# A change to a kernel

A Trainium2 kernel in Tile for eight cores. Each change is traced through the code before it is run; then its result is given, and at the end why.

## The inputs

From the reference program:

~~~python
kernel_name = 'mk_decoder_preln_d1_seqx_r8_8889a7'
~~~

The reference program's inputs, by name, type and shape, before any split over the cores:

~~~text
x: bfloat16 [8, 256, 256]
ctx_2048: bfloat16 [8, 1601, 256]
L0_attn_Wq: bfloat16 [256, 2048]
L0_attn_Wk: bfloat16 [256, 512]
L0_attn_Wv: bfloat16 [256, 512]
L0_attn_Wo: bfloat16 [2048, 256]
L0_xattn_q_w: bfloat16 [256, 256]
L0_xattn_q_b: bfloat16 [256]
L0_xattn_k_w: bfloat16 [256, 256]
L0_xattn_k_b: bfloat16 [256]
L0_xattn_v_w: bfloat16 [256, 256]
L0_xattn_v_b: bfloat16 [256]
L0_xattn_k_img_w: bfloat16 [256, 256]
L0_xattn_k_img_b: bfloat16 [256]
L0_xattn_v_img_w: bfloat16 [256, 256]
L0_xattn_v_img_b: bfloat16 [256]
L0_xattn_o_w: bfloat16 [256, 256]
L0_xattn_o_b: bfloat16 [256]
L0_xattn_norm_q_w: bfloat16 [256]
L0_xattn_norm_k_w: bfloat16 [256]
L0_xattn_norm_k_img_w: bfloat16 [256]
L0_ffn_Wr: bfloat16 [256, 8]
L0_ffn_Wg: bfloat16 [8, 256, 256]
L0_ffn_Wu: bfloat16 [8, 256, 256]
L0_ffn_Wd: bfloat16 [8, 256, 256]
~~~

## The kernel

This version passes the check below.

~~~python
from concourse import mybir
from concourse.masks import make_identity
F32 = mybir.dt.float32
BF16 = mybir.dt.bfloat16
I32 = mybir.dt.int32
ACTF = mybir.ActivationFunctionType
ALU = mybir.AluOpType
AX = mybir.AxisListType
CORES = ("core_a", "core_b", "hbm")
N_CTX = 1601
NT = 13
D = 256
def input_shard_spec():
    return {"x": (CORES, None, None), "ctx_2048": (CORES, None, None)}
def rows_of(t):
    return min(128, N_CTX - t * 128)
def interleave(main, fill, per):
    acc = 0.0
    for _ in main:
        acc += per
        while acc >= 1.0:
            acc -= 1.0
            next(fill, None)
    for _ in fill:
        pass
def kernel(tc, ins, outs):
    nc = tc.nc
    out = outs[0]
    V, S, T, G = nc.vector, nc.scalar, nc.tensor, nc.gpsimd
    with (
        tc.sbuf_pool(name="w", bufs=1) as wp,
        tc.sbuf_pool(name="t", bufs=2) as tp,
        tc.psum_pool(name="ps", bufs=1) as pp,
    ):
        def W(shape, dt, name):
            return wp.tile(shape, dt, name=name, tag=name)
        def TMP(shape, dt, tag, bufs=None):
            return tp.tile(shape, dt, name=tag, tag=tag, bufs=bufs)
        NB = {"mm": 3, "s": 2, "acc": 1}
        def PS(shape, dt=F32, tag="mm"):
            return pp.tile(shape, dt, name="ps_" + tag, tag=tag, bufs=NB[tag])
        with tc.block(schedule_with_timeline_sim=True):
            def wload(eng, name, shape, src):
                t = W(shape, BF16, name)
                eng.dma_start(out=t[:], in_=src)
                return t
            x_in = [wload(nc.sync, "x_in0", [128, D], ins["x"][0, 0:128])]
            x_in.append(wload(nc.sync, "x_in1", [128, D], ins["x"][0, 128:256]))
            wk = wload(nc.scalar, "wk", [128, 2, 512], ins["L0_attn_Wk"][:, :].rearrange("(c p) n -> p c n", p=128))
            wq = W([128, 2, 2048], BF16, "wq")
            wq_r = ins["L0_attn_Wq"][:, :].rearrange("(c p) n -> p c n", p=128)
            xw = {}
            def load_xw(eng, nm):
                xw[nm] = wload(eng, "xw_" + nm, [128, 2, D], ins[f"L0_xattn_{nm}_w"][:, :].rearrange("(c p) n -> p c n", p=128))
            nc.sync.dma_start(out=wq[:, :, 0:1024], in_=wq_r[:, :, 0:1024])
            nc.scalar.dma_start(out=wq[:, :, 1024:2048], in_=wq_r[:, :, 1024:2048])
            wv = wload(nc.sync, "wv", [128, 2, 512], ins["L0_attn_Wv"][:, :].rearrange("(c p) n -> p c n", p=128))
            load_xw(nc.scalar, "k_img")
            load_xw(nc.scalar, "q")
            wo = W([128, 16, D], BF16, "wo")
            wo_r = ins["L0_attn_Wo"][:, :].rearrange("(h p) n -> p h n", p=128)
            nc.sync.dma_start(out=wo[:, 0:8], in_=wo_r[:, 0:8])
            load_xw(nc.scalar, "k")
            ctx = W([128, NT, D], BF16, "ctx")
            ctx_img = ins["ctx_2048"][0, 0:256].rearrange("(t p) d -> p t d", p=128)
            ctx_txt = ins["ctx_2048"][0, 257:1537].rearrange("(t p) d -> p t d", p=128)
            nc.sync.dma_start(out=ctx[:, 0:2, :], in_=ctx_img)
            nc.sync.dma_start(out=wo[:, 8:16], in_=wo_r[:, 8:16])
            nc.sync.dma_start(out=ctx[0:64, 12, :], in_=ins["ctx_2048"][0, 1537:1601])
            nc.sync.dma_start(out=ctx[64:65, 12, :], in_=ins["ctx_2048"][0, 256:257])
            pcol_b, pcol = {}, {}
            for nm in ("k_img_b", "norm_k_img_w", "k_b", "norm_k_w", "norm_q_w"):
                pcol_b[nm] = wload(nc.sync, "pb_" + nm, [128, 2], ins["L0_xattn_" + nm][:].rearrange("(c p) -> p c", p=128))
            load_xw(nc.sync, "v_img")
            load_xw(nc.sync, "v")
            nc.sync.dma_start(out=ctx[:, 2:6, :], in_=ctx_txt[:, 0:4])
            nc.sync.dma_start(out=ctx[:, 6:12, :], in_=ctx_txt[:, 4:10])
            load_xw(nc.sync, "o")
            mw = {}
            for nm in ("Wg", "Wu", "Wd"):
                mw[nm] = wload(nc.sync, "mw_" + nm, [128, 8, 2, D], ins["L0_ffn_" + nm][:, :, :].rearrange("e (c p) f -> p e c f", p=128))
            ident = W([128, 128], BF16, "ident")
            make_identity(nc, ident[:])
            ones = W([128, 128], BF16, "ones")
            G.memset(ones[:], 1.0)
            mk0 = W([128, 2, 64], BF16, "mk0")
            G.memset(mk0[:], 0.0)
            G.affine_select(out=mk0[:, 0], in_=mk0[:, 0], pattern=[[1, 64]], base=0, channel_multiplier=-1, compare_op=ALU.is_ge, fill=-1e30)
            G.affine_select(out=mk0[:, 1], in_=mk0[:, 1], pattern=[[-1, 64]], base=-1, channel_multiplier=1, compare_op=ALU.is_ge, fill=-1e30)
            G.affine_select(out=mk0[:, 1], in_=mk0[:, 1], pattern=[[1, 64]], base=64, channel_multiplier=-1, compare_op=ALU.is_ge, fill=-1e30)
            mk1 = W([128, 64], BF16, "mk1")
            G.affine_select(out=mk1[:], in_=ones[:, 0:64], pattern=[[-1, 64]], base=-1, channel_multiplier=1, compare_op=ALU.is_ge, fill=0.0)
            G.affine_select(out=mk1[:], in_=mk1[:], pattern=[[1, 64]], base=64, channel_multiplier=-1, compare_op=ALU.is_ge, fill=0.0)
            vw = W([128, 3, 4, 129], BF16, "vw")
            G.memset(vw[:, :, :, 128:129], 1.0)
            brow = {}
            for nm in ("q", "o"):
                brow[nm] = W([128, D], BF16, "br_" + nm)
                G.memset(brow[nm][:], 0.0)
                G.dma_start(out=brow[nm][0:1, :], in_=ins[f"L0_xattn_{nm}_b"][:].unsqueeze(0))
            vcol = [wload(G, "vc_" + nm, [128, 2], ins[f"L0_xattn_{nm}_b"][:].rearrange("(c p) -> p c", p=128)) for nm in ("v_img", "v")]
            wr = wload(G, "wr", [128, 2, 8], ins["L0_ffn_Wr"][:, :].rearrange("(c p) e -> p c e", p=128))
            onesrow = W([128, 128], BF16, "onesrow")
            G.memset(onesrow[:], 0.0)
            for r in (0, 32, 64):
                G.memset(onesrow[r : r + 1, :], 1.0)
            pz = [W([128, 1152], BF16, f"pz{i}") for i in range(2)]
            for t in pz:
                G.memset(t[:].bitcast(F32), 0.0)
            for nm in pcol_b:
                pcol[nm] = W([128, 2], F32, "pf_" + nm)
                G.tensor_copy(out=pcol[nm][:], in_=pcol_b[nm][:])
            for nm in ("k_img", "k"):
                pcol[nm + "_bw"] = W([128, 2], F32, f"bw_{nm}")
                G.tensor_tensor(out=pcol[nm + "_bw"][:], in0=pcol[nm + "_b"][:], in1=pcol[f"norm_{nm}_w"][:], op=ALU.mult)
            wq4 = W([128, 2], F32, "wq4")
            G.tensor_scalar(out=wq4[:], in0=pcol["norm_q_w"][:], scalar1=0.25, scalar2=None, op0=ALU.mult)
            hm = W([128, 8, 128], BF16, "hm")
            G.memset(hm[:], 1.0)
            G.affine_select(out=hm[:], in_=hm[:], pattern=[[-16, 8], [0, 128]], base=0, channel_multiplier=1, compare_op=ALU.is_ge, fill=0.0)
            G.affine_select(out=hm[:], in_=hm[:], pattern=[[16, 8], [0, 128]], base=15, channel_multiplier=-1, compare_op=ALU.is_ge, fill=0.0)
            vbl = W([128, 2, 2, 128], BF16, "vbl")
            G.memset(vbl[:].bitcast(F32), 0.0)
            for i in range(2):
                for col in (32, 64):
                    G.tensor_copy(out=vbl[:, i, :, col : col + 1], in_=vcol[i][:].unsqueeze(2))
            vaug = W([128, NT, 16, 17], BF16, "vaug")
            G.memset(vaug[:, :, :, 16:17], 1.0)
            neghalf = W([128, 4], F32, "neghalf")
            G.memset(neghalf[:], -0.5)
            def rsqrt(v, n, tag):
                y = TMP([128, n], F32, tag + "_y")
                gate["pow"] = G.tensor_tensor(out=y[:], in0=v, in1=neghalf[:, 0:n], op=ALU.pow).ins
                return y
            def rsqrt_v(v256, tag):
                y = TMP([128, 1], F32, tag + "_y")
                z = TMP([128, 1], F32, tag + "_z")
                a = TMP([128, 1], F32, tag + "_a")
                V.tensor_scalar(out=y[:].bitcast(I32), in0=v256.bitcast(I32), scalar1=-0.5, scalar2=float(0x5F3759DF), op0=ALU.mult, op1=ALU.add)
                src = y
                for k, dst in ((3.0, z), (12.0, y)):
                    V.scalar_tensor_tensor(out=a[:], in0=src[:], scalar=v256, in1=src[:], op0=ALU.mult, op1=ALU.mult)
                    V.scalar_tensor_tensor(out=dst[:], in0=a[:], scalar=-k, in1=src[:], op0=ALU.add, op1=ALU.mult)
                    src = dst
                return y
            def ln_stats(src, mv, st_tag):
                st = TMP([128, 6], F32, st_tag)
                V.bn_stats(out=st[:], in_=src)
                V.bn_aggr(out=mv, in_=st[:])
            def ln_apply(src, mean, r, dst, tag, ptag="mm", eng="v"):
                xn = TMP([128, D], BF16, tag + "_xn")
                i = V.tensor_scalar(out=xn[:], in0=src, scalar1=mean, scalar2=r, op0=ALU.subtract, op1=ALU.mult)
                gate["xn"] = i.ins
                pt = PS([128, 2, 128], BF16, tag=ptag)
                for c in range(2):
                    T.transpose(out=pt[:, c, :], in_=xn[:, c * 128 : (c + 1) * 128], identity=ident[:])
                (S.copy if eng == "s" else V.tensor_copy)(out=dst, in_=pt[:])
            def layernorm_T(src, dst, tag, ptag="mm", eng="v"):
                mv = TMP([128, 2], F32, tag + "_mv")
                ln_stats(src, mv[:], tag + "_st")
                v = TMP([128, 1], F32, tag + "_v")
                if tag == "ln1":
                    V.tensor_scalar(out=v[:], in0=mv[:, 1:2], scalar1=1e-5, scalar2=256.0, op0=ALU.add, op1=ALU.mult)
                    r = rsqrt_v(v[:], tag)
                else:
                    V.tensor_scalar(out=v[:], in0=mv[:, 1:2], scalar1=1e-5, scalar2=None, op0=ALU.add)
                    r = rsqrt(v[:], 1, tag)
                ln_apply(src, mv[:, 0:1], r[:], dst, tag, ptag, eng)
            def warm(n, cols=512):
                p = PS([128, 512], tag="acc")
                dummy(p[:, 0:cols], n, wz[:, 0:cols])
            def dummy(dst, n, rhs):
                for i in range(n):
                    T.matmul(out=dst, lhsT=wz[:, 0:128], rhs=rhs, start=True, stop=True, skip_group_check=True)
            wz = W([128, 512], BF16, "wz")
            V.memset(wz[:], 0.0)
            warm(4)
            s0 = [PS([128, 2, 4, 128], tag="s") for _ in range(2)]
            for s_ in s0:
                for k2 in range(2):
                    T.matmul(out=s_[:, k2], lhsT=ident[:], rhs=mk0[:].rearrange("p b q -> p (b q)").unsqueeze(1).to_broadcast([128, 4, 128]), start=True, stop=False)
            zrec = W([128, 2, 48], F32, "zrec")
            x1 = W([128, 2, D], F32, "x1")
            xnT = W([128, 2, 256], BF16, "xnT")
            qT = W([128, 16, 256], BF16, "qT")
            kTw = W([128, 4, 256], BF16, "kTw")
            attnT = W([128, 2, 16, 128], BF16, "attnT")
            gate = {"dve": None}
            layernorm_T(x_in[0][:], xnT[:, :, 0:128], "ln1", "acc")
            with tc.issue_after(gate["xn"]):
                layernorm_T(x_in[1][:], xnT[:, :, 128:256], "ln1", "mm", "s")
            def win_attn1():
                def scores(kv):
                    s = PS([128, 2, 4, 64])
                    for b in range(2):
                        k0 = 64 * (1 + b)
                        T.matmul(out=s[:, b], lhsT=kTw[:, kv, k0 : k0 + 128], rhs=qT[:, 4 * kv : 4 * kv + 4, 64 * (2 + b) : 64 * (3 + b)], start=True, stop=True)
                    pr = pz[kv % 2]
                    live = pr[:].rearrange("p (b x) -> p b x", b=2)[:, :, 0:512].rearrange("p b (h q) -> p b h q", q=128)[:, :, :, 0:64]
                    S.activation(out=live, in_=s[:], func=ACTF.Exp, scale=1.0 / 128)
                    for b in range(2):
                        V.tensor_tensor(out=live[:, b], in0=live[:, b], in1=mk1[:].unsqueeze(1).to_broadcast([128, 4, 64]), op=ALU.mult)
                    return pr
                def values(kv, pr):
                    on = TMP([128, 4, 128], BF16, "won")
                    for hh in range(2):
                        o = PS([128, 2, 129])
                        for i in range(2):
                            h = 2 * hh + i
                            for b in range(2):
                                T.matmul(out=o[:, i, :], lhsT=pr[:, 512 * b + 128 * h : 512 * b + 128 * h + 128], rhs=vw[:, 1 + b, kv, :], start=b == 0, stop=b == 1)
                        rec = zrec[:, 1, 4 * kv + 2 * hh : 4 * kv + 2 * hh + 2].unsqueeze(2)
                        V.reciprocal(out=rec, in_=o[:, :, 128:129])
                        V.tensor_tensor(out=on[:, 2 * hh : 2 * hh + 2, :], in0=o[:, :, 0:128], in1=rec.to_broadcast([128, 2, 128]), op=ALU.mult)
                        yield
                    tr = PS([128, 4, 128], BF16)
                    for h in range(4):
                        T.transpose(out=tr[:, h, :], in_=on[:, h, :], identity=ident[:])
                    V.tensor_copy(out=attnT[:, 1, 4 * kv : 4 * kv + 4, :], in_=tr[:])
                    yield
                prs = [scores(0)]
                yield
                for kv in range(4):
                    if kv < 3:
                        prs.append(scores(kv + 1))
                        yield
                    yield from values(kv, prs[kv])
                y = PS([128, D])
                for h in range(16):
                    T.matmul(out=y[:], lhsT=attnT[:, 1, h, :], rhs=wo[:, h, :], start=h == 0, stop=h == 15)
                    if h % 4 == 3:
                        yield
                V.tensor_tensor(out=x1[:, 1, :], in0=y[:], in1=x_in[1][:], op=ALU.add)
                yield
            def win_attn0():
                p = PS([128, 4, 128], tag="acc")
                for kv in range(4):
                    for c in range(2):
                        T.matmul(out=p[:, kv, :], lhsT=wk[:, c, kv * 128 : (kv + 1) * 128], rhs=xnT[:, c, 0:128], start=c == 0, stop=c == 1)
                S.copy(out=kTw[:, :, 0:128], in_=p[:])
                for hb in range(4):
                    p = PS([128, 4, 128], tag="mm" if hb < 3 else "acc")
                    for j in range(4):
                        h = 4 * hb + j
                        for c in range(2):
                            T.matmul(out=p[:, j, :], lhsT=wq[:, c, h * 128 : (h + 1) * 128], rhs=xnT[:, c, 0:128], start=c == 0, stop=c == 1)
                    (S.copy if hb % 2 == 0 else V.tensor_copy)(out=qT[:, 4 * hb : 4 * hb + 4, 0:128], in_=p[:])
                prs = []
                for kk in range(2):
                    s = s0[kk]
                    for k2 in range(2):
                        kv = 2 * kk + k2
                        T.matmul(out=s[:, k2], lhsT=kTw[:, kv, 0:128], rhs=qT[:, 4 * kv : 4 * kv + 4, 0:128], start=False, stop=True)
                    pr = TMP([128, 2, 4, 128], BF16, "wp0")
                    S.activation(out=pr[:], in_=s[:], func=ACTF.Exp, scale=1.0 / 128)
                    prs.append(pr)
                    if kk == 0:
                        p = PS([128, 512], tag="acc")
                        for c in range(2):
                            T.matmul(out=p[:], lhsT=xnT[:, c, 0:128], rhs=wv[:, c, :], start=c == 0, stop=c == 1)
                        V.tensor_copy(out=vw[:, 0, :, 0:128], in_=p[:].rearrange("p (k d) -> p k d", k=4))
                transpose_w("k_img", "v")
                transpose_w("q")
                transpose_w("k")
                for kv in range(4):
                    pr = prs[kv // 2][:, kv % 2]
                    o = PS([128, 2, 512], tag="s")
                    ov = o[:, :, 0:258].rearrange("p a (i d) -> p a i d", d=129)
                    for h in range(4):
                        i = T.matmul(out=ov[:, h // 2, h % 2, :], lhsT=pr[:, h], rhs=vw[:, 0, kv, :], start=True, stop=True)
                    if kv == 3:
                        gate["pe"] = i.ins
                    rec = zrec[:, 0, 4 * kv : 4 * kv + 4].rearrange("p (a i) -> p a i", a=2).unsqueeze(3)
                    V.reciprocal(out=rec, in_=ov[:, :, :, 128:129])
                    on = TMP([128, 4, 128], BF16, "won0")
                    gate["dve"] = V.tensor_tensor(out=on[:].rearrange("p (a i) d -> p a i d", a=2), in0=ov[:, :, :, 0:128], in1=rec.to_broadcast([128, 2, 2, 128]), op=ALU.mult).ins
                    tr = PS([128, 4, 128], BF16)
                    for h in range(4):
                        T.transpose(out=tr[:, h, :], in_=on[:, h, :], identity=ident[:])
                    S.copy(out=attnT[:, 0, 4 * kv : 4 * kv + 4, :], in_=tr[:])
                y = PS([128, D], tag="acc")
                for h in range(16):
                    T.matmul(out=y[:], lhsT=attnT[:, 0, h, :], rhs=wo[:, h, :], start=h == 0, stop=h == 15)
                V.tensor_tensor(out=x1[:, 0, :], in0=y[:], in1=x_in[0][:], op=ALU.add)
            wT = {}
            ctxT = W([128, 2, NT * 128], BF16, "ctxT")
            kT = W([128, 2, NT * 128], BF16, "kT")
            ksq = W([128, 2, NT * 128], BF16, "ksq")
            rks = {}
            woP = W([128, 2, D], BF16, "woP")
            def transpose_w(nm, eng="s"):
                dst = W([128, 2, D], BF16, "wT_" + nm)
                pt = PS([128, 2, D], BF16)
                for c in range(2):
                    for o in range(2):
                        T.transpose(out=pt[:, c, o * 128 : (o + 1) * 128], in_=xw[nm][:, o, c * 128 : (c + 1) * 128], identity=ident[:])
                (S.copy if eng == "s" else V.tensor_copy)(out=dst[:], in_=pt[:])
                wT[nm] = dst
            def ctx_T(t0, n, eng="v"):
                pt = PS([128, 2, 512], BF16)
                w = min(n * 128, N_CTX - t0 * 128)
                for c in range(2):
                    for i in range(n):
                        r = rows_of(t0 + i)
                        T.transpose(out=pt[:, c, i * 128 : i * 128 + r], in_=ctx[:r, t0 + i, c * 128 : (c + 1) * 128], identity=ident[:r, :r])
                (S.copy if eng == "s" else V.tensor_copy)(out=ctxT[:, :, t0 * 128 : t0 * 128 + w], in_=pt[:, :, 0:w])
            def k_cols(a, b, nm, eng="v"):
                bias, wn = pcol[nm + "_b"], pcol[f"norm_{nm}_w"]
                for m in range(2):
                    p = PS([128, 512])
                    for c in range(2):
                        T.matmul(out=p[:, 0 : b - a], lhsT=wT[nm][:, c, m * 128 : (m + 1) * 128], rhs=ctxT[:, c, a:b], start=c == 0, stop=c == 1)
                    k, sq, ps = kT[:, m, a:b], ksq[:, m, a:b], p[:, 0 : b - a]
                    if eng == "v":
                        kb = TMP([128, 512], BF16, "kb")[:, 0 : b - a]
                        V.tensor_scalar(out=kb, in0=ps, scalar1=bias[:, m : m + 1], scalar2=None, op0=ALU.add)
                        V.tensor_tensor(out=sq, in0=kb, in1=kb, op=ALU.mult)
                        V.tensor_scalar(out=k, in0=kb, scalar1=wn[:, m : m + 1], scalar2=None, op0=ALU.mult)
                    else:
                        S.activation(out=k, in_=ps, func=ACTF.Identity, scale=wn[:, m : m + 1], bias=pcol[nm + "_bw"][:, m : m + 1])
                        S.activation(out=sq, in_=ps, func=ACTF.Square, bias=bias[:, m : m + 1])
            def k_norm(ts):
                n = len(ts)
                p = PS([128, NT])
                for i, t in enumerate(ts):
                    r = rows_of(t)
                    for m in range(2):
                        T.matmul(out=p[:r, i : i + 1], lhsT=ksq[:, m, t * 128 : t * 128 + r], rhs=ones[:, 0:1], start=m == 0, stop=m == 1)
                sq = W([128, n], F32, f"ssq{ts[0]}")
                f = n - (ts[-1] == NT - 1)
                if f < n:
                    V.memset(sq[:], 1.0)
                    V.tensor_scalar(out=sq[:65, f:n], in0=p[:65, f:n], scalar1=1.0 / 256, scalar2=1e-6, op0=ALU.mult, op1=ALU.add)
                V.tensor_scalar(out=sq[:, 0:f], in0=p[:, 0:f], scalar1=1.0 / 256, scalar2=1e-6, op0=ALU.mult, op1=ALU.add)
                r = rsqrt(sq[:], n, f"rk{ts[0]}")
                for i, t in enumerate(ts):
                    rks[t] = r[:, i : i + 1]
            def v_tile(t, eng="v"):
                p = PS([128, D])
                parts = [(0, rows_of(t), "v_img" if t < 2 else "v")] if t < NT - 1 else [(0, 64, "v"), (64, 65, "v_img")]
                for a, b, nm in parts:
                    for c in range(2):
                        T.matmul(out=p[a:b], lhsT=ctxT[:, c, t * 128 + a : t * 128 + b], rhs=wT[nm][:, c, :], start=c == 0, stop=c == 1)
                r = rows_of(t)
                (S.copy if eng == "s" else V.tensor_copy)(out=vaug[:r, t, :, 0:16], in_=p[:r].rearrange("p (h d) -> p h d", d=16))
            def ctx_first():
                ctx_T(0, 2)
                ctx_T(12, 1)
                yield
                k_cols(0, 256, "k_img", "s")
                yield
                k_cols(1536, 1600, "k", "s")
                k_cols(1600, 1601, "k_img", "s")
                yield
            def win1_proj():
                tok = slice(128, 256)
                p = PS([128, 2, 512], tag="s")
                pk = p[:, 0].rearrange("p (k t) -> p k t", k=4)
                for kv in range(4):
                    for c in range(2):
                        T.matmul(out=pk[:, kv, :], lhsT=wk[:, c, kv * 128 : (kv + 1) * 128], rhs=xnT[:, c, tok], start=c == 0, stop=c == 1)
                S.copy(out=kTw[:, :, tok], in_=pk)
                q = PS([128, 2, 512], tag="s")
                for vi, dst in ((1, p[:, 1]), (2, q[:, 0])):
                    for c in range(2):
                        T.matmul(out=dst, lhsT=xnT[:, c, 64 * vi : 64 * vi + 128], rhs=wv[:, c, :], start=c == 0, stop=c == 1)
                    S.copy(out=vw[:, vi, :, 0:128], in_=dst.rearrange("p (k d) -> p k d", k=4))
                yield
                p = PS([128, 2, 512], tag="s")
                for hb, dst in enumerate((q[:, 1], p[:, 0], p[:, 1], None)):
                    if hb == 3:
                        dst = PS([128, 2, 512], tag="s")[:, 0]
                    dst = dst.rearrange("p (j t) -> p j t", j=4)
                    for j in range(4):
                        h = 4 * hb + j
                        for c in range(2):
                            T.matmul(out=dst[:, j, :], lhsT=wq[:, c, h * 128 : (h + 1) * 128], rhs=xnT[:, c, tok], start=c == 0, stop=c == 1)
                    S.copy(out=qT[:, 4 * hb : 4 * hb + 4, tok], in_=dst)
                yield
            def ctx_second():
                transpose_w("v_img", "v")
                transpose_w("v", "v")
                yield
                for t in (0, 1):
                    v_tile(t)
                    yield
                v_tile(12)
                yield
                ctx_T(2, 4)
                yield
                k_cols(256, 768, "k")
                yield
                k_norm((2, 3, 4, 5))
                yield
            def ctx_rest():
                for t in (2, 3):
                    v_tile(t)
                    yield
                ctx_T(6, 4)
                yield
                k_cols(768, 1280, "k")
                yield
                k_norm((6, 7, 8, 9))
                yield
                for t in range(4, 8):
                    v_tile(t)
                    yield
                ctx_T(10, 2)
                yield
                k_cols(1280, 1536, "k")
                yield
                k_norm((10, 11))
                yield
                for t in range(8, 12):
                    v_tile(t)
                    yield
                pt = PS([128, 2, D], BF16)
                for c in range(2):
                    for o in range(2):
                        T.transpose(out=pt[:, c, o * 128 : (o + 1) * 128], in_=xw["o"][:, o, c * 128 : (c + 1) * 128], identity=ident[:])
                V.tensor_copy(out=woP[:], in_=pt[:])
                yield
                p = PS([128, D])
                for i in range(2):
                    for c in range(2):
                        T.matmul(out=p[:], lhsT=vbl[:, i, c, :], rhs=woP[:, c, :], start=i + c == 0, stop=i + c == 2)
                for r in (32, 64):
                    V.tensor_copy(out=brow["o"][r : r + 1, :], in_=p[r : r + 1])
                V.tensor_tensor(out=brow["o"][64:65, :], in0=p[64:65], in1=brow["o"][64:65, :], op=ALU.subtract)
                yield
            x2 = W([128, 2, D], F32, "x2")
            def feature_major(ob, nm):
                pt = PS([128, 2, 128], BF16)
                for c in range(2):
                    T.transpose(out=pt[:, c, :], in_=ob[:, 8 * c : 8 * c + 8, :].rearrange("p h d -> p (h d)"), identity=ident[:])
                oT = TMP([128, 2, 128], BF16, nm)
                V.tensor_copy(out=oT[:], in_=pt[:])
                return oT
            def o_proj(g, os):
                y = PS([128, D])
                T.matmul(out=y[:], lhsT=onesrow[:], rhs=brow["o"][:], start=True, stop=False)
                for i, o in enumerate(os):
                    for c in range(2):
                        T.matmul(out=y[:], lhsT=o[:, c, :], rhs=woP[:, c, :], start=False, stop=c == 1 and o is os[-1])
                V.tensor_tensor(out=x2[:, g, :], in0=y[:], in1=x1[:, g, :], op=ALU.add)
            def q_head(g, tag):
                xt = TMP([128, 2, 128], BF16, "xn2T")
                layernorm_T(x1[:, g, :], xt[:], "ln2", tag)
                p = PS([128, D], tag=tag)
                T.matmul(out=p[:], lhsT=onesrow[:], rhs=brow["q"][:], start=True, stop=False)
                for c in range(2):
                    T.matmul(out=p[:], lhsT=xt[:, c, :], rhs=wT["q"][:, c, :], start=False, stop=c == 1)
                if g == 0:
                    dummy(PS([128, 512], tag="s")[:, 0:256], 8, xt[:])
                sq = TMP([128, D], F32, "qsq")
                qs = TMP([128, 1], F32, "qss")
                S.activation(out=sq[:], in_=p[:], func=ACTF.Square, accum_out=qs[:])
                V.tensor_scalar(out=qs[:], in0=qs[:], scalar1=1.0 / 256, scalar2=1e-6, op0=ALU.mult, op1=ALU.add)
                rq = rsqrt(qs[:], 1, "rq")
                gate["rq"] = gate["pow"]
                qn = TMP([128, D], BF16, "qn")
                V.tensor_scalar(out=qn[:], in0=p[:], scalar1=rq[:], scalar2=None, op0=ALU.mult)
                pt = PS([128, 2, 128], BF16, tag=tag)
                for c in range(2):
                    T.transpose(out=pt[:, c, :], in_=qn[:, c * 128 : (c + 1) * 128], identity=ident[:])
                qs_ = TMP([128, 2, 128], BF16, "qs_")
                qp = TMP([128, 2, 8, 128], BF16, "qp")
                for c in range(2):
                    V.tensor_scalar(out=qs_[:, c, :], in0=pt[:, c, :], scalar1=wq4[:, c : c + 1], scalar2=None, op0=ALU.mult)
                    for a, b in ((0, 4), (4, 8)) if c == 0 else ((0, 8),):
                        V.tensor_tensor(out=qp[:, c, a:b], in0=hm[:, a:b], in1=qs_[:, c, :].unsqueeze(1).to_broadcast([128, b - a, 128]), op=ALU.mult)
                return qp
            def xattn(g):
                qp = q_head(g, "acc" if g == 0 else "mm")
                yield
                st = {}
                def finish(nm):
                    acc = st["acc"]
                    k = 16 if nm == "oiT" else 32
                    rec = zrec[:, g, k : k + 16].unsqueeze(2)
                    V.reciprocal(out=rec, in_=acc[:, :, 16:17])
                    ob = TMP([128, 16, 16], BF16, "ob")
                    V.tensor_tensor(out=ob[:], in0=acc[:, :, 0:16], in1=rec.to_broadcast([128, 16, 16]), op=ALU.mult)
                    return feature_major(ob, nm)
                def av(vt, lo, hi, pr, c, first, last):
                    if first and c == 0:
                        st["acc"] = PS([128, 16, 17], tag="acc")
                    for j in range(8):
                        h = 8 * c + j
                        T.matmul(
                            out=st["acc"][:, h, :],
                            lhsT=pr[lo:hi, j, :],
                            rhs=vaug[lo:hi, vt, h, :],
                            start=first and h == 0,
                            stop=last,
                            skip_group_check=True,
                        )
                def av_steps(t, half, prs):
                    if t == NT - 1:
                        av(t, 64, 65, prs[t, half], half, False, True)
                        if half == 1:
                            st["oi"] = finish("oiT")
                            for hf in range(2):
                                av(t, 0, 64, prs[t, hf], hf, True, False)
                    else:
                        av(t, 0, 128, prs[t, half], half, t == 0, t == NT - 2)
                units = [(t, half) for t in (0, 1, NT - 1, *range(2, NT - 1)) for half in range(2)]
                prs = {}
                for u, (t, c) in enumerate(units):
                    rows = rows_of(t)
                    s = PS([128, 8, 128], tag="s")
                    for b in range(2):
                        gate["score"] = T.matmul(out=s[:rows, 4 * b : 4 * b + 4, :], lhsT=kT[:, c, t * 128 : t * 128 + rows], rhs=qp[:, c, 4 * b : 4 * b + 4, :], start=True, stop=True).ins
                    pr = TMP([128, 8, 128], BF16, "pr", bufs=6)
                    prs[t, c] = pr
                    S.activation(out=pr[:rows], in_=s[:rows], func=ACTF.Exp, scale=rks[t][:rows])
                    if u >= 2:
                        av_steps(*units[u - 2], prs)
                    yield
                for u in (-2, -1):
                    av_steps(*units[u], prs)
                if g == 1:
                    p = PS([128, 512], tag="s")
                    dummy(p[:], 3, prs[units[-1]][:, 0:4, :])
                ot = finish("otT")
                o_proj(g, [st["oi"], ot])
                if g == 1:
                    S.activation(out=TMP([128, 1], F32, "pre")[:], in_=prs[units[-1]][:, 0, 0:1], func=ACTF.Silu)
                    dummy(p[:, 0:256], 20, ot[:])
                yield
            o_sb0 = W([128, D + 2], BF16, "o_sb0")
            G.memset(o_sb0[:, D : D + 2], 0.0)
            o_sb1 = W([128, D], BF16, "o_sb1")
            def moe(g):
                last = g == 1
                xt = TMP([128, 2, 128], BF16, "xn3T")
                layernorm_T(x2[:, g, :], xt[:], "ln3")
                yield
                p = PS([128, 8])
                for c in range(2):
                    T.matmul(out=p[:], lhsT=xt[:, c, :], rhs=wr[:, c, :], start=c == 0, stop=c == 1)
                lg = TMP([128, 8], F32, "lg")
                V.tensor_copy(out=lg[:], in_=p[:])
                m8 = TMP([128, 8], F32, "m8")
                V.max(out=m8[:], in_=lg[:])
                th = TMP([128, 2], F32, "rth")
                V.tensor_tensor(out=th[:, 0:1], in0=m8[:, 0:1], in1=m8[:, 1:2], op=ALU.subtract)
                S.activation(out=th[:, 0:1], in_=th[:, 0:1], func=ACTF.Tanh, scale=0.5)
                V.tensor_scalar(out=th[:, 1:2], in0=th[:, 0:1], scalar1=-0.5, scalar2=0.5, op0=ALU.mult, op1=ALU.add)
                wa = TMP([128, 8], F32, "wa")
                w8 = TMP([128, 8], F32, "w8")
                V.tensor_scalar(out=wa[:], in0=lg[:], scalar1=m8[:, 0:1], scalar2=th[:, 0:1], op0=ALU.is_ge, op1=ALU.mult)
                V.tensor_scalar(out=w8[:], in0=lg[:], scalar1=m8[:, 1:2], scalar2=th[:, 1:2], op0=ALU.is_ge, op1=ALU.mult)
                V.tensor_tensor(out=w8[:], in0=w8[:], in1=wa[:], op=ALU.add)
                if not last:
                    V.tensor_scalar(out=w8[:], in0=w8[:], scalar1=0.5, scalar2=None, op0=ALU.mult)
                yield
                acc = x2[:, g, :]
                if last:
                    def gate_up(e):
                        p = PS([128, 2, 2, 2, 128], tag="s")
                        for i in range(2):
                            for u, nm_ in enumerate(("Wg", "Wu")):
                                for f in range(2):
                                    for c in range(2):
                                        T.matmul(out=p[:, i, u, f, :], lhsT=mw[nm_][:, e + i, c, f * 128 : (f + 1) * 128], rhs=xt[:, c, :], start=c == 0, stop=c == 1)
                        return p
                    def hidden(p, single):
                        gs = TMP([128, 2, 2, 128], BF16, "gs2")
                        hh = TMP([128, 2, 2, 128], BF16, "hh2")
                        for sl in (slice(0, 1), slice(1, 2)) if single else (slice(0, 2),):
                            S.activation(out=gs[:, sl], in_=p[:, sl, 0], func=ACTF.Silu)
                            V.tensor_tensor(out=hh[:, sl], in0=p[:, sl, 1], in1=gs[:, sl], op=ALU.mult)
                        return hh
                    def down(e, hh):
                        y = PS([128, 2, D])
                        for i in range(2):
                            for f in range(2):
                                T.matmul(out=y[:, i], lhsT=hh[:, i, f, :], rhs=mw["Wd"][:, e + i, f, :], start=f == 0, stop=f == 1)
                        for i in range(2):
                            V.scalar_tensor_tensor(out=(o_sb1[:] if e + i == 7 else acc), in0=y[:, i], scalar=w8[:, e + i : e + i + 1], in1=acc, op0=ALU.mult, op1=ALU.add)
                    ps = [gate_up(0), gate_up(2)]
                    for e in (0, 2, 4, 6):
                        hh = hidden(ps[e // 2], e in (0, 6))
                        down(e, hh)
                        if e < 4:
                            ps.append(gate_up(e + 4))
                    yield
                    return
                for e in range(8):
                    p = PS([128, 2, 2, 128])
                    for u, nm_ in enumerate(("Wg", "Wu")):
                        for f in range(2):
                            for c in range(2):
                                T.matmul(out=p[:, u, f, :], lhsT=mw[nm_][:, e, c, f * 128 : (f + 1) * 128], rhs=xt[:, c, :], start=c == 0, stop=c == 1)
                    gs = TMP([128, 2, 128], BF16, "gs")
                    th = TMP([128, 2, 128], BF16, "th")
                    S.activation(out=th[:], in_=p[:, 0], func=ACTF.Tanh, scale=0.5)
                    V.scalar_tensor_tensor(out=gs[:], in0=th[:], scalar=1.0, in1=p[:, 0], op0=ALU.add, op1=ALU.mult)
                    hh = TMP([128, 2, 128], BF16, "hh")
                    V.tensor_tensor(out=hh[:], in0=p[:, 1], in1=gs[:], op=ALU.mult)
                    yield
                    y = PS([128, D])
                    for f in range(2):
                        T.matmul(out=y[:], lhsT=hh[:, f, :], rhs=mw["Wd"][:, e, f, :], start=f == 0, stop=f == 1)
                    V.scalar_tensor_tensor(out=(o_sb0[:, 0:D] if e == 7 else acc), in0=y[:], scalar=w8[:, e : e + 1], in1=acc, op0=ALU.mult, op1=ALU.add)
                    yield
            SAFE_LO, SAFE_HI = 1e-30, 1e20
            def unsafe(g):
                ok = TMP([128, 48], F32, "ok")
                V.tensor_scalar(out=ok[:], in0=zrec[:, g], scalar1=SAFE_LO, scalar2=None, op0=ALU.is_ge)
                V.scalar_tensor_tensor(out=ok[:], in0=zrec[:, g], scalar=SAFE_HI, in1=ok[:], op0=ALU.is_le, op1=ALU.mult)
                cnt = TMP([128, 1], F32, "okn")
                V.tensor_reduce(out=cnt[:], in_=ok[:], axis=AX.X, op=ALU.add)
                cb = TMP([128, 1], BF16, "okb")
                V.tensor_copy(out=cb[:], in_=cnt[:])
                p = PS([128, 1])
                T.matmul(out=p[0:1], lhsT=cb[:], rhs=ones[:, 0:1], start=True, stop=True)
                bad = o_sb0[0:1, D : D + 1] if g == 0 else W([1, 1], I32, "bad1")[:]
                if g == 0:
                    V.tensor_scalar(out=bad, in0=p[0:1], scalar1=128.0 * 48, scalar2=None, op0=ALU.is_lt)
                else:
                    V.scalar_tensor_tensor(out=bad, in0=p[0:1], scalar=128.0 * 48, in1=o_sb0[0:1, D : D + 1], op0=ALU.is_lt, op1=ALU.max)
                return bad
            def flag_of(bad, engines=mybir.ALL_ENGINES):
                return nc.values_load(bad, engines=engines, min_val=0, max_val=1, skip_runtime_bounds_check_because="a comparison result")
            def neg_max(s_, tag):
                m = TMP([128, 1], F32, tag)
                V.tensor_reduce(out=m[:], in_=s_, axis=AX.X, op=ALU.max)
                return m
            def slow_window(g):
                tok = slice(128 * g, 128 * g + 128)
                nk = 128 * (g + 1)
                for h in range(16):
                    kv = h // 4
                    p = PS([128, 256])
                    T.matmul(out=p[:, 0:nk], lhsT=qT[:, h, tok], rhs=kTw[:, kv, 0:nk], start=True, stop=True)
                    s_ = TMP([128, 256], F32, "sl_s")[:, 0:nk]
                    V.tensor_scalar(out=s_, in0=p[:, 0:nk], scalar1=1.0 / 128, scalar2=None, op0=ALU.mult)
                    G.affine_select(out=s_, in_=s_, pattern=[[-1, nk]], base=128 * g, channel_multiplier=1, compare_op=ALU.is_ge, fill=-3e38)
                    G.affine_select(out=s_, in_=s_, pattern=[[1, nk]], base=63 - 128 * g, channel_multiplier=-1, compare_op=ALU.is_ge, fill=-3e38)
                    m = neg_max(s_, "sl_m")
                    V.tensor_scalar(out=m[:], in0=m[:], scalar1=-1.0, scalar2=None, op0=ALU.mult)
                    pr = TMP([128, 256], BF16, "sl_p")
                    z = TMP([128, 1], F32, "sl_z")
                    S.activation(out=pr[:, 0:nk], in_=s_, func=ACTF.Exp, bias=m[:], accum_out=z[:])
                    V.reciprocal(out=z[:], in_=z[:])
                    pt = PS([128, 2, 128], BF16)
                    prT = TMP([128, 2, 128], BF16, "sl_pT")
                    for i in range(g + 1):
                        T.transpose(out=pt[:, i, :], in_=pr[:, 128 * i : 128 * i + 128], identity=ident[:])
                    V.tensor_copy(out=prT[:, 0 : g + 1], in_=pt[:, 0 : g + 1])
                    o = PS([128, 128])
                    for i in range(g + 1):
                        T.matmul(out=o[:], lhsT=prT[:, i, :], rhs=vw[:, 2 * i, kv, 0:128], start=i == 0, stop=i == g)
                    on = TMP([128, 128], BF16, "sl_on")
                    V.tensor_scalar(out=on[:], in0=o[:], scalar1=z[:], scalar2=None, op0=ALU.mult)
                    pt = PS([128, 128], BF16)
                    T.transpose(out=pt[:], in_=on[:], identity=ident[:])
                    V.tensor_copy(out=attnT[:, g, h, :], in_=pt[:])
                y = PS([128, D])
                for h in range(16):
                    T.matmul(out=y[:], lhsT=attnT[:, g, h, :], rhs=wo[:, h, :], start=h == 0, stop=h == 15)
                V.tensor_tensor(out=x1[:, g, :], in0=y[:], in1=x_in[g][:], op=ALU.add)
            def slow_cross(g):
                qp = q_head(g, "mm")
                rkb = ctxT[:].rearrange("p c k -> p (c k)").bitcast(F32)
                idf = TMP([128, 128], F32, "sl_id", bufs=1)
                V.tensor_copy(out=idf[:], in_=ident[:])
                onf = TMP([128, 128], F32, "sl_one", bufs=1)
                V.memset(onf[:], 1.0)
                for t in range(NT):
                    r = rows_of(t)
                    dg = TMP([128, 128], F32, "sl_dg")
                    V.tensor_scalar(out=dg[:r, 0:r], in0=idf[:r, 0:r], scalar1=rks[t][:r], scalar2=None, op0=ALU.mult)
                    p = PS([128, 128])
                    T.matmul(out=p[:, 0:r], lhsT=onf[:r, :], rhs=dg[:r, 0:r], start=True, stop=True)
                    V.tensor_copy(out=rkb[:, t * 128 : t * 128 + r], in_=p[:, 0:r])
                of = TMP([128, 16, 16], F32, "sl_o", bufs=1)
                for h in range(16):
                    c, j = h // 8, h % 8
                    s_ = ctx[:].rearrange("p t d -> p (t d)").bitcast(F32)
                    for a in range(0, N_CTX, 512):
                        b = min(a + 512, N_CTX)
                        p = PS([128, 512])
                        T.matmul(out=p[:, 0 : b - a], lhsT=qp[:, c, j, :], rhs=kT[:, c, a:b], start=True, stop=True)
                        V.tensor_tensor(out=s_[:, a:b], in0=p[:, 0 : b - a], in1=rkb[:, a:b], op=ALU.mult)
                    mi = neg_max(s_[:, 0:256], "sl_m")
                    V.tensor_tensor(out=mi[:], in0=mi[:], in1=s_[:, 1600:1601], op=ALU.max)
                    mt = neg_max(s_[:, 256:1600], "sl_mt")
                    for m in (mi, mt):
                        V.tensor_scalar(out=m[:], in0=m[:], scalar1=-1.0, scalar2=None, op0=ALU.mult)
                    pr = ksq[:, 0]
                    z = TMP([128, 3], F32, "sl_xz")
                    for k, (a, b, m) in enumerate(((0, 256, mi), (1600, 1601, mi), (256, 1600, mt))):
                        S.activation(out=pr[:, a:b], in_=s_[:, a:b], func=ACTF.Exp, bias=m[:], accum_out=z[:, k : k + 1])
                    V.tensor_tensor(out=z[:, 0:1], in0=z[:, 0:1], in1=z[:, 1:2], op=ALU.add)
                    V.reciprocal(out=z[:], in_=z[:])
                    prT = ksq[:, 1].rearrange("p (t q) -> p t q", q=128)
                    for t0 in range(0, NT, 4):
                        pt = PS([128, 4, 128], BF16)
                        n = min(4, NT - t0)
                        r = rows_of(t0 + n - 1)
                        for i in range(n):
                            ri = rows_of(t0 + i)
                            T.transpose(out=pt[:ri, i, :], in_=pr[:, (t0 + i) * 128 : (t0 + i) * 128 + ri], identity=ident[:])
                        V.tensor_copy(out=prT[:r, t0 : t0 + n, :], in_=pt[:r, 0:n, :])
                    L = NT - 1
                    o = PS([128, 16])
                    for k, (t, a, b) in enumerate(((0, 0, 128), (1, 0, 128), (L, 64, 65))):
                        T.matmul(out=o[:], lhsT=prT[a:b, t, :], rhs=vaug[a:b, t, h, 0:16], start=k == 0, stop=k == 2)
                    V.tensor_scalar(out=of[:, h, :], in0=o[:], scalar1=z[:, 0:1], scalar2=None, op0=ALU.mult)
                    o = PS([128, 16])
                    for t in range(2, NT):
                        b = 128 if t < L else 64
                        T.matmul(out=o[:], lhsT=prT[0:b, t, :], rhs=vaug[0:b, t, h, 0:16], start=t == 2, stop=t == L)
                    V.scalar_tensor_tensor(out=of[:, h, :], in0=o[:], scalar=z[:, 2:3], in1=of[:, h, :], op0=ALU.mult, op1=ALU.add)
                ob = TMP([128, 16, 16], BF16, "ob")
                V.tensor_copy(out=ob[:], in_=of[:])
                o_proj(g, [feature_major(ob, "otT")])
            every = [W([128, 8, D + 2 * (g == 0)], BF16, f"every{g}") for g in range(2)]
            any0 = W([1, 1], I32, "any0")
            def gather(g):
                ev, src = every[g], (o_sb0 if g == 0 else o_sb1)
                with tc.collective(replica_groups=[list(range(8))], shared_outs=[ev[:]], sems=1) as cc:
                    (recv,) = cc.sems
                    cc.remote_dma_broadcast_einops(ev[:], src[:], remote_sem=recv, repeat="R p f -> S p R f")
                    cc.wait_inc(recv, 16, acquire=[ev[:]])
                nc.sync.dma_start(out=out[:, g * 128 : (g + 1) * 128, :].rearrange("r p d -> p r d"), in_=ev[:, :, 0:D])
            win_attn0()
            with tc.issue_after(gate["pe"]), tc.issue_after(gate["dve"]):
                for _ in ctx_first():
                    pass
                k_norm((0, 1, 12))
            with tc.issue_after(gate["pe"]):
                for _ in win1_proj():
                    pass
            a0, a1 = xattn(0), xattn(1)
            next(a0)
            w1 = win_attn1()
            for _ in range(6):
                next(w1)
            second = ctx_second()
            next(second)
            next(a0)
            with tc.issue_after(gate["score"]):
                for _ in range(3):
                    next(second)
            def ctx_fill():
                for _ in second:
                    yield
                    if next(w1, 1) is None:
                        yield
                rest = ctx_rest()
                for _ in rest:
                    yield
                    for _ in range(3):
                        if next(w1, 1) is None:
                            yield
                next(a1)
            interleave(a0, ctx_fill(), 2.8)
            unsafe(0)
            for _ in range(8):
                next(a1)
            interleave(a1, moe(0), 1.0)
            bad1 = unsafe(1)
            gather(0)
            m1 = moe(1)
            next(m1)
            next(m1)
            V.tensor_reduce(out=any0[:], in_=every[0][0:1, :, D : D + 1].rearrange("p r o -> p (r o)"), axis=AX.X, op=ALU.max)
            for _ in m1:
                pass
        with tc.If(flag_of(bad1) != 0, preferred_fallthrough_block=False):
            for g in range(2):
                slow_window(g)
                slow_cross(g)
                for _ in moe(g):
                    pass
        gather(1)
        again = flag_of(any0[:], engines=[mybir.EngineType.Pool, mybir.EngineType.SP])
        for arm in tc.Switch({mybir.EngineType.Pool: again, mybir.EngineType.SP: again}, 2):
            if arm == 1:
                gather(0)
~~~

## The check

Each version is built for the chip and then run in the instruction-level simulator with its race detector on. The run must end, and the outputs must be finite and agree with the reference within bounds. A version can fail by a data race, a semaphore race, a deadlock, NaN or inf, wrong values, a read of memory that it has not written, or a refusal by the build. The simulator fills memory that was never written with NaN and refuses most reads of bytes that still belong to an earlier tile. Tile gives a tile its slot at its first write; tiles of one tag take their slots in the order in which the code first writes them, while other ready work may be reordered; a deadlock over slots is found when the kernel is built.

## Change 1, to the kernel above

~~~diff
--- before.py
+++ after.py
@@ -1,3 +1,4 @@
+from itertools import islice
 from concourse import mybir
 from concourse.masks import make_identity
 F32 = mybir.dt.float32
@@ -36,7 +37,7 @@
             return wp.tile(shape, dt, name=name, tag=name)
         def TMP(shape, dt, tag, bufs=None):
             return tp.tile(shape, dt, name=tag, tag=tag, bufs=bufs)
-        NB = {"mm": 3, "s": 2, "acc": 1}
+        NB = {"mm": 2, "s": 2, "acc": 1, "acc1": 1}
         def PS(shape, dt=F32, tag="mm"):
             return pp.tile(shape, dt, name="ps_" + tag, tag=tag, bufs=NB[tag])
         with tc.block(schedule_with_timeline_sim=True):
@@ -188,7 +189,7 @@
             gate = {"dve": None}
             layernorm_T(x_in[0][:], xnT[:, :, 0:128], "ln1", "acc")
             with tc.issue_after(gate["xn"]):
-                layernorm_T(x_in[1][:], xnT[:, :, 128:256], "ln1", "mm", "s")
+                layernorm_T(x_in[1][:], xnT[:, :, 128:256], "ln1", "acc1", "s")
             def win_attn1():
                 def scores(kv):
                     s = PS([128, 2, 4, 64])
@@ -239,7 +240,7 @@
                         T.matmul(out=p[:, kv, :], lhsT=wk[:, c, kv * 128 : (kv + 1) * 128], rhs=xnT[:, c, 0:128], start=c == 0, stop=c == 1)
                 S.copy(out=kTw[:, :, 0:128], in_=p[:])
                 for hb in range(4):
-                    p = PS([128, 4, 128], tag="mm" if hb < 3 else "acc")
+                    p = PS([128, 4, 128], tag=("mm", "mm", "acc1", "acc")[hb])
                     for j in range(4):
                         h = 4 * hb + j
                         for c in range(2):
@@ -484,7 +485,7 @@
                     return feature_major(ob, nm)
                 def av(vt, lo, hi, pr, c, first, last):
                     if first and c == 0:
-                        st["acc"] = PS([128, 16, 17], tag="acc")
+                        st["acc"] = PS([128, 16, 17], tag="acc1" if g == 1 else "acc")
                     for j in range(8):
                         h = 8 * c + j
                         T.matmul(
@@ -495,23 +496,27 @@
                             stop=last,
                             skip_group_check=True,
                         )
+                L = NT - 1
+                order = (0, 1, L, *range(2, L)) if g == 0 else (*range(6, L), *range(2, 6), L, 0, 1)
+                parts = {"oiT": (64, 65), "otT": (0, 64)}
+                nms = ("oiT", "otT") if g == 0 else ("otT", "oiT")
                 def av_steps(t, half, prs):
-                    if t == NT - 1:
-                        av(t, 64, 65, prs[t, half], half, False, True)
+                    if t == L:
+                        av(t, *parts[nms[0]], prs[t, half], half, False, True)
                         if half == 1:
-                            st["oi"] = finish("oiT")
+                            st[nms[0]] = finish(nms[0])
                             for hf in range(2):
-                                av(t, 0, 64, prs[t, hf], hf, True, False)
+                                av(t, *parts[nms[1]], prs[t, hf], hf, True, False)
                     else:
-                        av(t, 0, 128, prs[t, half], half, t == 0, t == NT - 2)
-                units = [(t, half) for t in (0, 1, NT - 1, *range(2, NT - 1)) for half in range(2)]
+                        av(t, 0, 128, prs[t, half], half, t == order[0], t == order[-1])
+                units = [(t, half) for t in order for half in range(2)]
                 prs = {}
                 for u, (t, c) in enumerate(units):
                     rows = rows_of(t)
                     s = PS([128, 8, 128], tag="s")
                     for b in range(2):
                         gate["score"] = T.matmul(out=s[:rows, 4 * b : 4 * b + 4, :], lhsT=kT[:, c, t * 128 : t * 128 + rows], rhs=qp[:, c, 4 * b : 4 * b + 4, :], start=True, stop=True).ins
-                    pr = TMP([128, 8, 128], BF16, "pr", bufs=6)
+                    pr = TMP([128, 8, 128], BF16, "pr", bufs=8)
                     prs[t, c] = pr
                     S.activation(out=pr[:rows], in_=s[:rows], func=ACTF.Exp, scale=rks[t][:rows])
                     if u >= 2:
@@ -522,8 +527,8 @@
                 if g == 1:
                     p = PS([128, 512], tag="s")
                     dummy(p[:], 3, prs[units[-1]][:, 0:4, :])
-                ot = finish("otT")
-                o_proj(g, [st["oi"], ot])
+                ot = finish(nms[1])
+                o_proj(g, [st[nms[0]], ot])
                 if g == 1:
                     S.activation(out=TMP([128, 1], F32, "pre")[:], in_=prs[units[-1]][:, 0, 0:1], func=ACTF.Silu)
                     dummy(p[:, 0:256], 20, ot[:])
@@ -746,23 +751,26 @@
             with tc.issue_after(gate["score"]):
                 for _ in range(3):
                     next(second)
-            def ctx_fill():
-                for _ in second:
-                    yield
-                    if next(w1, 1) is None:
+            rest = ctx_rest()
+            def fill_a():
+                for fill in (second, islice(rest, 7)):
+                    for _ in fill:
                         yield
-                rest = ctx_rest()
-                for _ in rest:
-                    yield
-                    for _ in range(3):
-                        if next(w1, 1) is None:
-                            yield
+                        for _ in range(2):
+                            if next(w1, 1) is None:
+                                yield
+                for _ in w1:
+                    yield
                 next(a1)
-            interleave(a0, ctx_fill(), 2.8)
+            def both():
+                for _ in range(12):
+                    yield next(a0)
+                    yield next(a1)
+                yield from a0
+            interleave(islice(a0, 13), fill_a(), 2.0)
+            interleave(both(), rest, 0.6)
             unsafe(0)
-            for _ in range(8):
-                next(a1)
-            interleave(a1, moe(0), 1.0)
+            interleave(a1, moe(0), 1.3)
             bad1 = unsafe(1)
             gather(0)
             m1 = moe(1)
~~~

### Trace

1. Hunks in order.
- `islice` imported.
- `NB`: "mm" 3→2 slots, new PSUM tag "acc1" with 1 slot.
- Second `ln1` transpose tile moves to "acc1".
- Q projection tiles: mm, mm, acc1, acc.
- `st["acc"]` uses "acc1" for g=1.
- New `order`, `parts`, `nms`: g=1 runs tiles 6..11, 2..5, 12, 0, 1, text sum first.
- `pr` bufs 6→8 (SBUF pool "t").
- `finish(nms[1])`, `o_proj(g, [st[nms[0]], ot])`.
- Driver: `fill_a`, `both`, new interleave rates; `a0` and `a1` now overlap, and `rest` is split at 7.

2. PSUM space. "mm" tiles are at most [128,512] fp32, or [128,2,512] bf16, 2048 B, one bank. "s" [128,8,128] fp32 is 4096 B, two banks. "acc1": [128,4,128] fp32 2048 B, [128,16,17] fp32 1088 B, one bank. Total 2 + 4 + 1 + 1 = 8 banks, which the Trainium skill, "PSUM — Partial Sum Buffer", gives as the number per partition. It fits exactly. `pr` grows by 2 × 2048 B per partition; the SBUF total is dominated by `mw` (3 × 8 KiB), `wq`, `wo` 8 KiB each, and growth of 4 KiB is small.

3. Does g=1 accumulate correctly? Tile 6 is `order[0]`: `first` opens a new acc, `start=first and h == 0` clears the bank's bits once, other heads overwrite, and half 1 overwrites too. Tiles 7..11, 2..5 add. At t=12 `parts["otT"] = (0, 64)` adds text rows with stop; `finish("otT")` uses k=32. Then `parts["oiT"] = (64, 65)` opens a new acc1 tile, tiles 0 and 1 add, `t == order[-1]` (1) stops. `finish("oiT")` uses k=16. `o_proj` sums both. For g=0 `order[0]=0`, `order[-1]=11`, the old behaviour. The arithmetic closes.

4. Yield counts. `xattn`: 1 after `q_head`, 26 units, 1 final. Before the interleave `a0` has done `q_head` and u0. `w1` has 1 + 4+4+4+3 + 4 + 1 = 21 yields, 6 consumed, 15 left. `second` has 7 yields: transposes, v0, v1, v12, `ctx_T(2,4)`, `k_cols(256,768)`, `k_norm((2..5))`; 4 consumed, 3 left. `rest`: r1 v2, r2 v3, r3 `ctx_T(6,4)`, r4 `k_cols(768,1280)`, r5 `k_norm((6..9))`, r6–r9 v4..v7, r10 `ctx_T(10,2)`, r11 `k_cols(1280,1536)`, r12 `k_norm((10,11))`, r13–r16 v8..v11, r17 `woP`, r18 `brow["o"]`.

5. First interleave, two fills after each of u1..u13. Fill calls: 1 s5, 4 s6, 7 s7, each followed by two w1 steps; 10 r1, 13 r2, 16 r3, 19 r4, 22 r5 (call 23 takes the 15th w1 step), 24 r6, 25 r7, 26 runs `next(a1)` (`q_head(1)`, after `x1[:,1]` was written at call 23). Before unit u, 2(u−1) calls are done.
- u6 (t=2) needs `rks[2]`, call 7 ≤ 10. 
- av of u6 at u8 needs v2, call 10 ≤ 14; av of u8 at u10 needs v3, 13 ≤ 18.
- av of u10 (t=4) at u12 needs v4 = r6, call 24, but only 22 calls precede u12.
Is this right? Units: u0,1 t0; u2,3 t1; u4,5 t12; u6,7 t2; u8,9 t3; u10,11 t4; u12,13 t5. At u12 `av_steps(*units[10], prs)` runs `av(4, 0, 128, ..., c=0)` with `rhs=vaug[lo:hi, vt, h, :]`, vt=4.

6. Recount of the fill calls against the code. For each item of `fill`: `yield`, then twice `next(w1, 1) is None` → yield. So an item is traced in the call that precedes its yield, and costs 3 calls while w1 lasts. Item k (1-based over s5,s6,s7,r1..r7) falls at call 3k−2: s5 1, s6 4, s7 7, r1 10, r2 13, r3 16, r4 19, r5 22. w1 steps used through r4: 7 × 2 = 14. After r5: call 23 takes step 15 (the `x1` add, yields None). Call 24: `next(w1, 1)` finds w1 finished, returns 1, no yield; the loop moves to r6, `v_tile(4)`, and yields. Call 25: r7, `v_tile(5)`. So v4 is traced at call 24.
w1 recount: first `next` gives `scores(0)` yield (1); kv 0..2 each 1 + 3 yields (12); kv 3 three (3); `h % 4 == 3` four (4); last (1): 21. The count holds.

7. Main loop: `interleave` takes a main item, then fills. `islice(a0, 13)` item 1 is u1, then calls 1–2; item n is un, then calls 2n−1, 2n. u12 is traced after call 22; calls 23–24 follow it; u13 follows call 24. So at u12 the eight matmuls for heads 0..7 read `vaug[:, 4, 0:8, :]` before `v_tile(4)` is traced. At u13 the av of u11 (t=4, heads 8..15) comes after call 24 and finds v4 written.

8. Who wrote `vaug[:, 4, 0:8, 0:16]` before that read? `G.memset(vaug[:, :, :, 16:17], 1.0)` writes only column 16. Columns 0:16 of tile 4 are written only by the copy in `v_tile(4)`. Dependencies follow trace order, so the later copy waits on the matmul as write-after-read, and the matmul reads bytes never written. `vaug` has its own slot in `wp`, so no earlier tile owns the bytes. The read occurs on every schedule. The values, NaN-filled, would enter `acc[:, 0:8, 0:16]`, then `ob`, `x2[:,0]`; column 16 stays finite, so `zrec` is in range and the slow path is not taken to repair it.

9. Remaining driver, briefly. `both` yields a0 u14, a1 u0, a0 u15, …; item n is followed by cumulative floor(0.6n) fills from r8. a0 av(t6) at u16 is item 5, a1 av(t6) at u2 is item 6; r8 (v6) falls after item 2. v7 = r9 after item 4; a0 u18 is item 9. v8 = r13 is fill 6, after item 10 or, by float rounding, 11; a0 u20 is item 13, a1 u6 item 14. `rks[10]` = r12 is fill 5, after item 9; a1 u8 is item 18. v11 = r16, fill 9, after about item 15; a1 av(t11) comes at u12, later. `woP` and `brow` (fills 10, 11) arrive by about item 19, ahead of a0's `o_proj` at item 25. These orders close.

10. Slots. With both streams alive each holds up to three or four `pr` tiles, within 8. The two acc tiles sit on separate tags. "mm" holders in `q_head(1)` use `p` and `pt`: `p` is read into `qn` before `pt` is written, two slots suffice. `rsqrt` tags `rk…` are distinct. `TMP` "oiT"/"otT" have 2 slots for two streams. No slot cycle is found.

11. Weighing. One fault is certain on every schedule: the AV matmuls at u12 of `a0` read `vaug[:, 4, 0:8, 0:16]` before `v_tile(4)` writes it. The build has nothing evident to refuse. The first event is a read of never-written SBUF; it is forecast to be reported as such, with NaN in the output as the downstream form if the read is let through.

Verdict before the run: it reads memory that it has not written, or goes out of bounds (chance of passing: 3 in 100).

### Result

The version read memory that it had not written, or went out of bounds.

~~~text
concourse.bass_interp.WorkerFailure: Worker process crashed during simulation: 1 (exit code 1), 2 (exit code 1), 3 (exit code 1), 4 (exit code 1), 5 (exit code 1), 6 (exit code 1), 7 (exit code 1), 8 (exit code 1)
Worker 1 raised RuntimeError: Attempt to read data for sbuf tensor vaug_222 (id: 50) accessed memory that's partially uninitialized
(The other workers' errors are in this exception's `raised`, and on stderr.)
~~~

## Trying a fix

Steps 5 to 8 of the trace found it: `vaug_222` is `vaug`, read partially uninitialized at u12 after 22 fill calls, while `v_tile(4)` comes in call 24. At least 24 calls must precede u12, so the new 2.0 rate is the line to mend.

~~~diff
--- before.py
+++ after.py
@@ -768,5 +768,5 @@
                     yield next(a1)
                 yield from a0
-            interleave(islice(a0, 13), fill_a(), 2.0)
+            interleave(islice(a0, 13), fill_a(), 2.3)
             interleave(both(), rest, 0.6)
             unsafe(0)
~~~

At rate 2.3, 25 calls precede u12, so `v_tile(4)` and `v_tile(5)` both come first, one call to spare. Call 26, `q_head(1)`, then follows u12, still after the `x1` add of call 23. The second interleave keeps its counts, and every later `vaug`, `kT` and `rks` read follows its write. The failing version already built, so space fits; the moved `q_head(1)` could still meet a slot or a race that the first fault hid. Chance of passing: 88 in 100.

The patched version passed the check.

The pass bears out that `v_tile(4)` is now traced before u12; it was not run on a chip. The patch cures the fault and gives up only the 2.0 pacing, so `q_head(1)` is traced one unit earlier. "At least 24 calls must precede u12" holds only for the printed fill order: one `w1` step per item in `fill_a` would bring `v_tile(4)` to call 17, untried.

## Why change 1 failed

The deciding rule comes from the code's trace order, and the first run bears it out: a read traced before its writer does not wait for it. In the original kernel `v_tile(4)` also fell at call 24, but rate 2.8 put 30 calls before u12.

A chip would be harmed: by the code, those matmuls would add stale SBUF bytes into the g=0 text sum (not run).

The trace in hindsight. Steps 6, 7 and 8 decided it, and they hold.

Step 2's "dominated by" is false: it leaves out `qT` and `attnT`, 8 KiB each, and the eight `pr` buffers, 16 KiB together. It passed over the SBUF total without a sum, and step 10 closed slot cycles by a short survey; the failing version reaching simulation settles both for the build. Step 9's orders from `rest` item 8 onward stand unchanged in the patched version, whose pass supports them in the simulator. Step 8's claim that the slow path would not be taken is not run. The trace named no second fault, and the patched version showed none.

To carry over. When a change alters the rate or nesting of interleaved generators in a Tile kernel, number the fill calls, including the point where an inner generator runs out. Then confirm that each producer such as `v_tile(t)` is traced before the first consumer of that slice.
